# A change to a kernel

A Trainium2 kernel in Tile. Each change is traced through the code before it is run; then its result is given, and at the end why.

## The kernel

This version passes the check below. Parts that the changes do not touch are left out, as marked.

~~~python
import math
from contextlib import ExitStack
import concourse.bass as bass
import concourse.tile as tile
from concourse import mybir
from concourse.masks import make_identity
from concourse._compat import with_exitstack
F32 = mybir.dt.float32
BF16 = mybir.dt.bfloat16
I32 = mybir.dt.int32
U32 = mybir.dt.uint32
AF = mybir.ActivationFunctionType
ALU = mybir.AluOpType
AX = mybir.AxisListType
PSUM = bass.MemoryType.PSUM
DRAM = bass.MemoryType.DRAM
P = 128
C = 256
KC = C // P
N = 3125
NT = 25
NP = NT * P
BIG = 1e30
G = 4
GW = 8
GB = 64
GV = 4
NB = 5
KH = 32
HB = 3
HN = 3
SLOTS = [5, 6, 7, 8, 8, 9, 9, 10, 10, 11, 11, 12, 13, 13, 14, 15, 16, 17, 18, 20, 23, 27, 31, 26, 5]
BINS = 2 * KH + 1
BLOCKS = [(b * 512, min(512, NP - b * 512)) for b in range((NP + 511) // 512)]
def pool_of(tc, **kw):
    return tc.tile_pool(reuse_waits="tile", **kw)
# ... lines 37 to 43 left out
class Kernel:
# ... lines 45 to 47 left out
        self.const = ctx.enter_context(pool_of(tc, name="const", bufs=1))
        self.dram = ctx.enter_context(pool_of(tc, name="dram", bufs=1, space=DRAM))
        c = self.const
        self.ident = c.tile([P, P], F32, name="ident")
# ... lines 52 to 54 left out
        self.row = c.tile([P, P], F32, name="row")
        nc.gpsimd.iota(self.row, pattern=[[1, P]], base=0, channel_multiplier=0, allow_small_or_imprecise_dtypes=True)
        self.part = c.tile([P, 1], F32, name="part")
        nc.gpsimd.iota(self.part, pattern=[[0, 1]], base=0, channel_multiplier=1, allow_small_or_imprecise_dtypes=True)
        self.node = c.tile([P, NT], F32, name="node")
        nc.gpsimd.iota(self.node, pattern=[[P, NT]], base=0, channel_multiplier=1, allow_small_or_imprecise_dtypes=True)
        self.before = c.tile([P, P], F32, name="before")
        nc.vector.tensor_scalar(self.before, self.row, self.part, None, op0=ALU.is_lt)
        self.after = c.tile([P, P], F32, name="after")
        nc.vector.tensor_scalar(self.after, self.row, self.part, None, op0=ALU.is_gt)
# ... lines 65 to 72 left out
        self.xs = c.tile([P, NT, C], F32, name="xs")
# ... lines 74 to 79 left out
        src = bass.AP(tensor=ap.tensor, offset=ap.offset, ap=[[0, P], [1, width]])
# ... lines 81 to 87 left out
        with pool_of(tc, name=name + "_l", bufs=1) as lp, pool_of(tc, name=name + "_p", bufs=1, space=PSUM) as pp:
# ... lines 89 to 96 left out
    def stats(self, pool, src, t0, n, name):
        nc = self.nc
        mv = pool.tile([P, n, 2], F32, name=name + "_mv", bufs=NT // n)
# ... lines 100 to 103 left out
        rs = pool.tile([P, n], F32, name=name + "_rs", bufs=NT // n)
# ... lines 105 to 107 left out
    def norm(self, pool, z):
        for t0 in range(0, NT, NB):
            mv, rs = self.stats(pool, self.xs, t0, NB, "ln")
# ... lines 111 to 113 left out
    def transposed(self, psum, z, zT, then=None):
# ... lines 115 to 125 left out
    def scatter(self, table, idx, in_, group):
        i = self.nc.gpsimd.indirect_dma_start(
            out=table, out_offset=bass.IndirectOffsetOnAxis(ap=idx, axis=0), in_=in_, in_offset=None)
        self.tc.declare_no_dep(i.ins, group=group, reason="every edge or node has a row of its own")
        self.tc.add_to_no_dep_group(group, i.ins)
        return i
    def edges_by_destination(self, name, src_ap, dst_ap, E, zc):
        nc, tc = self.nc, self.tc
        L = Edges()
        T = L.T = (E + P - 1) // P
# ... lines 136 to 143 stand in the diff
        with pool_of(tc, name="s0", bufs=1) as sp:
            L.tab = sp.tile([P, T, 3], I32, name="tab")
            dst = sp.tile([P, T], I32, name="dst")
            src = sp.tile([P, T], I32, name="src")
            if rest:
                nc.vector.memset(dst[96:, :], NP - 1)
                nc.vector.memset(src[96:, :], 0)
# ... lines 151 to 165 left out
            with pool_of(tc, name="sp0", bufs=1, space=PSUM) as pp:
# ... lines 167 to 176 left out
                L.wrong = self.const.tile([1, 1], I32, name="wrong")
                nc.vector.tensor_copy(L.wrong, total)
            r = nc.values_load(L.wrong[0:1, 0:1], min_val=0, max_val=P)
# ... lines 180 to 186 stand in the diff
            L.all = self.dram.tile([P, T, 3], I32, name=name + "_all")
            nc.sync.dma_start(out=L.all, in_=L.tab)
            with pool_of(tc, name="bp", bufs=1, space=PSUM) as pp:
                for _ in self.bounds(L, sp, pp, table, dstf):
# ... lines 191 to 196 left out
    def counting_sort(self, L, src, dst, dstf):
        nc, tc = self.nc, self.tc
        T, Ep, name = L.T, L.Ep, L.name
        table = self.dram.tile([Ep, 3], I32, name=name + "_table")
        with pool_of(tc, name="s1", bufs=1) as sp, pool_of(tc, name="s2", bufs=2) as wp:
# ... lines 202 to 233 left out
                po = pp.tile([32, 1], F32, name="po")
# ... lines 235 to 247 left out
                    hp = pp.tile([32, G, P], F32, name="hp", bufs=1)
# ... lines 249 to 292 left out
        def exchange(src, dst, h, flip, in_psum=False):
# ... lines 294 to 331 left out
    def sort_packed(self, name, src_ap, dst_ap, E, zc):
        nc, tc = self.nc, self.tc
        L = Edges()
        T = L.T = E // P
        L.Ep = E
        L.name, L.zc, L.group, L.heads = name, zc, GB, 4
        self.edge_tiles(L)
        with ExitStack() as scope:
# ... lines 340 to 357 left out
            L.table = self.dram.tile([P, T], F32, name=name + "_dst")
            nc.sync.dma_start(out=L.table, in_=dstf)
            L.sources = self.dram.tile([P, T], I32, name=name + "_src")
            nc.sync.dma_start(out=L.sources, in_=ij[:, 0, :])
        return L
    def sorted_bounds(self, L, sp, pp):
        dstf = sp.tile([P, L.T], F32, name="dstf3")
        self.nc.sync.dma_start(out=dstf, in_=L.table)
        yield from self.bounds(L, sp, pp, L.table, dstf)
# ... lines 367 to 374 stand in the diff
        nc.vector.memset(dnext, -5.0)
        nc.sync.dma_start(out=dnext[: P - 1, :], in_=L.table[1:, 0:1])
        self.marks(L, sp, dstf, dnext)
    def bounds(self, L, sp, pp, table, dstf):
        nc, tc, T, Ep = self.nc, self.tc, L.T, L.Ep
        heads = pp.tile([P, P], F32, name="heads")
        nc.tensor.transpose(heads, dstf[:, 0:1].to_broadcast([P, P]), self.ident)
# ... lines 382 to 388 left out
        at = sp.tile([P, NT], I32, name="at")
# ... lines 390 to 407 left out
        nc.vector.tensor_scalar(nxt, self.row, 1.0, self.part, op0=ALU.add, op1=ALU.is_equal)
# ... lines 409 to 422 left out
        nc.vector.scalar_tensor_tensor(dump, self.node, float(Ep), first, op0=ALU.add, op1=ALU.subtract)
# ... lines 424 to 438 left out
        nc, const, T, zc, name = self.nc, self.const, L.T, L.zc, L.name
        L.first = const.tile([P, NT], I32, name=name + "_first")
        L.end = const.tile([P, NT], I32, name=name + "_end")
        L.dst0 = const.tile([P, 1], I32, name=name + "_dst0")
        L.Z = self.dram.tile([L.Ep + NP, zc], F32, name=name + "_Z")
# ... lines 444 to 447 left out
    def mark_tiles(self, L, pool):
        T, name = L.T, L.name
        L.keep = pool.tile([P, T], F32, name=name + "_keep")
        L.cont = pool.tile([P, 1], F32, name=name + "_cont")
        NG = (T + L.group - 1) // L.group
        L.penG = pool.tile([P, NG * L.heads * (L.group + 1) + 1], F32, name=name + "_penG")
        L.CM = pool.tile([P, P], F32, name=name + "_CM")
        L.fix = pool.tile([P, 1], I32, name=name + "_fix")
        L.penL = pool.tile([8, P + 1], F32, name=name + "_penL")
    def chain_marks(self, L, sp, dstf):
        nc, tc, T = self.nc, self.tc, L.T
        GW, GH = L.group, L.heads
# ... lines 460 to 469 left out
        with pool_of(tc, name="cmp", bufs=1, space=PSUM) as pp:
# ... lines 471 to 487 left out
        nc, tc, T = self.nc, self.tc, L.T
# ... lines 489 to 497 left out
        S = self.S = Rows()
        const = self.const
        NR = HB + NT
        S.src = const.tile([P, S.total], I32, name="r_src")
        S.pen = const.tile([P, S.total], F32, name="r_pen")
        S.at = const.tile([P, len(S.groups)], I32, name="r_at")
        S.id = const.tile([P, NT], I32, name="r_id")
        S.to = const.tile([P, HN, HB * P], F32, name="r_to")
        S.of = const.tile([P, HB, HN, P], F32, name="r_of")
        S.head = const.tile([P, HB], F32, name="r_head")
        S.many = const.tile([P, HN], F32, name="r_many")
        S.penH = const.tile([8, HB * P + 1], F32, name="r_penH")
        S.bad = const.tile([1, 1], I32, name="r_bad")
# ... lines 511 to 520 left out
        nc.vector.tensor_scalar(real, self.node, float(N), None, op0=ALU.is_lt)
        data = new([P, NT, 3], "r_data")
# ... lines 523 to 537 left out
        after, ones = new([P, P], "r_after", BF16), new([P, P], "r_ones", BF16)
# ... lines 539 to 569 left out
        at = keep.rearrange("p b t -> p (b t)").rearrange("p (t b) -> p t b", b=BINS)
# ... lines 571 to 576 left out
        table = self.dram.tile([NP, 3], F32, name="r_table")
# ... lines 578 to 586 left out
        fb = NT - HN
        nh = n[:, fb:]
        nc.vector.tensor_scalar(S.many, nh, 0.0, None, op0=ALU.is_gt)
# ... lines 590 to 592 left out
        ps = pp.tile([P, 2, HN], F32, name="r_small", bufs=1)
# ... lines 594 to 613 left out
        of = pp.tile([P, HB, 3], F32, name="r_small", bufs=1)
# ... lines 615 to 617 left out
        row = new([P, HB, 3], "r_row")
# ... lines 619 to 628 left out
        nc.vector.tensor_scalar(S.head, part, 0.0, None, op0=ALU.is_equal)
# ... lines 630 to 663 left out
        ps = pp.tile([1, 1], F32, name="r_small", bufs=1)
# ... lines 665 to 687 left out
        nc, tc, T = self.nc, self.tc, L.T
        table = self.dram.tile([NP, L.zc], F32, name=tag + "_D")
# ... lines 690 to 692 left out
        with pool_of(tc, name=tag + "z", bufs=1) as sp:
# ... lines 694 to 706 left out
        with pool_of(tc, name=tag + "aw", bufs=2) as sp:
# ... lines 708 to 716 left out
        nc, tc, T, Ep = self.nc, self.tc, L.T, L.Ep
# ... lines 718 to 723 left out
        with pool_of(tc, name=tag + "k", bufs=1) as kp:
# ... lines 725 to 736 left out
                zT = sp.tile([P, KC, NP], F32, name="zT")
# ... lines 738 to 779 left out
    def weigh(self, L, carry, vp, pp, t, n, l, g, H, dh):
        nc = self.nc
        W = H * (dh + 1)
        vals = lambda x: x.rearrange("p n (h d) -> p n h d", h=H)
        flat = lambda x: x.rearrange("p h n -> p (h n)")
        heads = lambda x: x.rearrange("p (h d) -> p h d", h=H)
        prev = None
        if carry is None:
            nc.vector.memset(l[:, :, 0:1], -BIG)
        else:
            nc.vector.tensor_copy(l[:, :, 0:1], carry[1])
        if n < GW:
            nc.vector.memset(l[:, :, n + 1 :], -BIG)
        o = t // GW * 8 * (GW + 1)
        n1 = H * (GW + 1)
        f = vp.tile([P, n1], F32, name="f")
        m = vp.tile([P, H, GW + 1], F32, name="m")
        nc.vector.tensor_tensor_scan(f, L.penG[:, o : o + n1], flat(l), -BIG, op0=ALU.add, op1=ALU.max)
        nc.vector.tensor_tensor_scan(
            flat(m)[:, ::-1], L.penG[:, o + 1 : o + 1 + n1][:, ::-1], f[:, ::-1], -BIG, op0=ALU.add, op1=ALU.max)
        d = vp.tile([P, H, GW + 1], F32, name="d")
        nc.vector.tensor_tensor(d, l, m, ALU.subtract)
        e = pp.tile([P, H, GW + 1], F32, name="e", bufs=1)
        nc.scalar.activation(e, d, AF.Exp)
        nc.scalar.copy(g[:, :n, W:].rearrange("p n h -> p h n"), m[:, :, 1 : n + 1])
        if carry is not None:
            prev = vp.tile([P, W], F32, name="acc")
            nc.vector.tensor_tensor(heads(prev), heads(carry[0]), e[:, :, 0:1].to_broadcast([P, H, dh + 1]), ALU.mult)
        for j0 in range(0, n, GV):
            k = min(GV, n - j0)
            v = pp.tile([P, GV, W], F32, name="v", bufs=1)
            nc.vector.tensor_tensor(
                vals(v)[:, :k], vals(g[:, j0 : j0 + k, :W]),
                e[:, :, j0 + 1 : j0 + k + 1].rearrange("p h n -> p n h").unsqueeze(3).to_broadcast([P, k, H, dh + 1]), ALU.mult)
            for j in range(k):
                to = g[:, j0 + j, :W]
                if prev is None:
                    nc.vector.tensor_copy(to, v[:, j, :])
                else:
                    nc.vector.scalar_tensor_tensor(
                        to, prev, L.keep[:, t + j0 + j : t + j0 + j + 1], v[:, j, :], op0=ALU.mult, op1=ALU.add)
                prev = to
        return prev, m[:, :, n : n + 1]
# ... lines 823 to 828 left out
        with pool_of(tc, name=tag + "n", bufs=3) as np_, pool_of(tc, name=tag + "np", bufs=1, space=PSUM) as pp:
# ... lines 830 to 861 left out
    def join_chunks(self, L, tag, OUT, R, mR, H, dh):
# ... lines 863 to 866 left out
        with pool_of(tc, name=tag + "j", bufs=1) as sp, pool_of(tc, name=tag + "jp", bufs=1, space=PSUM) as pp:
            F = sp.tile([P, W + H], F32, name="fixrow")
# ... lines 869 to 902 left out
        def load(w):
            self.nc.sync.dma_start(out=w[:, :, :Fh], in_=ap.rearrange("(k p) f -> p k f", p=P))
        return load
    def add_to_x(self, t, v):
        self.nc.vector.tensor_tensor(self.xs[:, t, :], self.xs[:, t, :], v, ALU.add)
# ... lines 908 to 916 left out
        with pool_of(tc, name="g0", bufs=1) as sp:
# ... lines 918 to 927 left out
        with pool_of(tc, name="g1", bufs=1) as sp:
            def load(w):
                for k in range(KC):
                    nc.sync.dma_start(
                        out=w[:, k, :C].rearrange("p (h d) -> p h d", h=8),
                        in_=a["L1_gnn_W"][:, k * P : (k + 1) * P, :].rearrange("h p d -> p h d"))
# ... lines 934 to 939 left out
        with pool_of(tc, name="g2", bufs=1) as sp:
# ... lines 941 to 954 left out
    def gnn3_edges(self, L):
        nc, tc, a, T, Ep = self.nc, self.tc, self.a, L.T, L.Ep
        H, dh = 8, 32
# ... lines 958 to 963 left out
        with pool_of(tc, name="g3t", bufs=1) as sp, pool_of(tc, name="g3tp", bufs=2, space=PSUM) as pp:
# ... lines 965 to 978 left out
            zT = sp.tile([P, KC, NP], F32, name="zT")
# ... lines 980 to 997 left out
            self.transposed(pp, z, zT, project)
        with pool_of(tc, name="g3k", bufs=1) as kp:
            R = kp.tile([P, W], F32, name="R")
            mR = kp.tile([P, H], F32, name="mR")
            we = kp.tile([P, KC, C], F32, name="we")
# ... lines 1003 to 1008 stand in the diff
                pairs = [(t, j) for t in range(0, T, GW) for j in range(0, min(GW, T - t), 2)]
                at, proj = {}, {}
                def project(i):
# ... lines 1012 to 1014 left out
                    n = min(GW, T - t)
                    if j == 0:
                        at[t] = vp.tile([P, GW, C], F32, name="at", bufs=2)
# ... lines 1018 to 1065 left out
        self.E = self.dram.tile([E, C], F32, name="E")
# ... lines 1067 to 1122 left out
    def gnn3_rows(self):
# ... lines 1124 to 1129 left out
        with pool_of(tc, name="r3t", bufs=1) as sp, pool_of(tc, name="r3tp", bufs=2, space=PSUM) as pp:
# ... lines 1131 to 1140 left out
            zT = sp.tile([P, KC, NP], F32, name="zT")
            def project(t):
                o = sp.tile([P, 4, C], F32, name="qskv", bufs=3)
                for i in (0, 2):
                    ps = pp.tile([P, 2, C], F32, name=f"ps{i}")
                    for k in range(KC):
                        nc.tensor.matmul(ps, zT[:, k, t * P : (t + 1) * P], w[:, k, i : i + 2, :], start=(k == 0), stop=(k == KC - 1))
                    nc.vector.tensor_tensor(o[:, i : i + 2, :], ps, b[:, i : i + 2, :], ALU.add)
                nc.vector.tensor_tensor(o[:, 1, :], o[:, 1, :], self.xs[:, t, :], ALU.add)
# ... lines 1150 to 1158 stand in the diff
        bo = f3.tile([8, C], F32, name="bo")
        nc.sync.dma_start(out=bo, in_=a["L3_ffn_bo"])
        self.bn3 = []
        EC = 16
        for i in "12":
            cols = self.columns(f3, [a[f"L3_ffn_{x}{i}"] for x in ("b", "g", "be", "m", "v")], EC, "bn" + i)
            b_, ga, be, m_, v_ = (cols[:, j * EC : (j + 1) * EC] for j in range(5))
            nc.scalar.activation(v_, v_, AF.Sqrt, bias=self.eps3)
            nc.vector.reciprocal(v_, v_)
            nc.vector.tensor_tensor(v_, v_, ga, ALU.mult)
            nc.vector.tensor_tensor(b_, b_, m_, ALU.subtract)
            nc.vector.tensor_tensor(b_, b_, v_, ALU.mult)
# ... lines 1171 to 1184 stand in the diff
                self.gather(qh[:, t, :], row_of(QX), S.id[:, fb + t : fb + t + 1])
# ... lines 1186 to 1231 stand in the diff
                    for b_ in range(HB):
                        nc.tensor.transpose(ps[:, b_ * P : (b_ + 1) * P], mh[:, b_, :], self.ident)
                    self.mT = vp.tile([H, HB * P], F32, name="mT", bufs=1)
                    nc.scalar.copy(self.mT, ps)
# ... lines 1236 to 1246 left out
                def scale():
                    v = sums[:, :, :C].rearrange("p b (h d) -> p b h d", h=H)
                    nc.vector.tensor_tensor(v, v, ms.unsqueeze(3).to_broadcast([P, HB, H, dh]), ALU.mult)
                    w_ = sums[:, :, C : C + H]
                    nc.vector.tensor_tensor(w_, w_, ms, ALU.mult)
                def total(t):
                    ps = misc([P, C + 2 * H])
# ... lines 1254 to 1259 stand in the diff
                n, t0 = len(u), u[0]
                mv = mvs.pop(t0)
                hold = {}
                def root():
                    rs = hold["rs"] = vp.tile([P, 4], F32, name="rs")
                    hold["z"] = vp.tile([P, 4, C], F32, name="z4", bufs=1)
                    nc.scalar.activation(rs[:, :n], mv[:, :n, 1], AF.Sqrt, bias=self.eps5)
                def norm(j):
                    rs, z = hold["rs"], hold["z"]
# ... lines 1269 to 1303 stand in the diff
                    k = min(2, n - j0)
# ... lines 1305 to 1319 stand in the diff
                light = i >= HB
# ... lines 1321 to 1328 stand in the diff
                    else:
                        x = qx if t < fb else qh[:, t - fb, :]
                        nc.scalar.copy(q_, x[:, :C])
# ... lines 1332 to 1340 stand in the diff
                nc.vector.tensor_tensor(k_, k_, q_.unsqueeze(1).to_broadcast([P, n, C]), ALU.mult)
                l = vp.tile([P, H, GW + 1], F32, name="l")
# ... lines 1343 to 1345 left out
                nc.vector.tensor_tensor(ln, ln, S.pen[:, o : o + n].unsqueeze(1).to_broadcast([P, H, n]), ALU.add)
# ... lines 1347 to 1368 left out
                was = acc if acc is not None else before
                if was is not None:
# ... lines 1371 to 1373 left out
                    nc.vector.tensor_tensor(heads(scaled), heads(was), e0.unsqueeze(2).to_broadcast([P, H, dh]), ALU.mult)
                    old = vp.tile([P, H], F32, name="old")
# ... lines 1376 to 1382 stand in the diff
                for j, x in enumerate(terms):
                    nc.tensor.matmul(acc, self.ident, x, start=(j == 0), stop=(j == len(terms) - 1))
                if last and not light:
                    nc.scalar.copy(sums[:, i, :C], acc)
                    nc.scalar.copy(sums[:, i, C : C + H], den)
                    nc.scalar.copy(mh[:, i, :], m)
                    if i == HB - 1:
                        todo += many_join()
                elif last:
                    def finish(t=t, den=den, acc=acc):
                        u = unit_of[t]
                        r = vp.tile([P, H], F32, name="r")
                        nc.vector.tensor_scalar(r, den, 1e-16, None, op0=ALU.add)
                        nc.vector.reciprocal(r, r)
                        nc.vector.tensor_tensor(heads(ys), heads(acc), r.unsqueeze(2).to_broadcast([P, H, dh]), ALU.mult)
                        nc.vector.tensor_tensor(self.xs[:, t, :], self.xs[:, t, :], ys, ALU.add)
                        if u[0] not in mvs:
# ... lines 1400 to 1412 stand in the diff
        w = s.shape[2]
        mx = pool.tile([P, n, 8], F32, name=tag + "_mx")
# ... lines 1415 to 1450 left out
    def experts(self, E, F, load1, load2, func, b1, g, zT, acc, tag, beside):
        nc, tc = self.nc, self.tc
        FC = F // P
        with pool_of(tc, name=tag + "b", bufs=1) as bp, pool_of(tc, name=tag + "bp", bufs=1, space=PSUM) as bpp, \
                pool_of(tc, name=tag + "w", bufs=2) as wp, pool_of(tc, name=tag + "h", bufs=2) as hp, \
                pool_of(tc, name=tag + "wp", bufs=3, space=PSUM) as pp:
            work = beside(bp, bpp)
            for e in range(E):
                w1 = wp.tile([P, KC, F], F32, name="w1")
                w2 = wp.tile([P, FC, C], F32, name="w2")
                load1(e, w1)
                load2(e, w2)
                for b0, n in BLOCKS:
                    hT = hp.tile([P, FC, 512], F32, name="hT")
                    for f in range(FC):
                        ps = pp.tile([P, 512], F32, name="ps1")
                        for k in range(KC):
                            nc.tensor.matmul(ps[:, :n], w1[:, k, f * P : (f + 1) * P], zT[:, k, b0 : b0 + n], start=(k == 0), stop=(k == KC - 1))
                        nc.scalar.activation(hT[:, f, :n], ps[:, :n], func, bias=b1[:, e * FC + f : e * FC + f + 1])
                    for i in range(n // P):
                        t = b0 // P + i
                        po = pp.tile([P, C], F32, name="ps2")
                        for f in range(FC):
                            nc.tensor.matmul(po, hT[:, f, i * P : (i + 1) * P], w2[:, f, :], start=(f == 0), stop=(f == FC - 1))
                        nc.vector.scalar_tensor_tensor(acc[:, t, :], po, g(e, t), acc[:, t, :], op0=ALU.mult, op1=ALU.add)
                    for _ in range(6):
                        next(work, None)
            for _ in work:
                pass
# ... lines 1480 to 1504 left out
    def ffn0(self, beside):
        nc, tc, a = self.nc, self.tc, self.a
        E, F = 16, 512
# ... lines 1508 to 1516 left out
    def routed_experts(self, sp, z, ix, pr, beside):
        nc, tc, a = self.nc, self.tc, self.a
        E, F, TS = 16, 512, 256
        FC = F // P
# ... lines 1521 to 1595 left out
        NI = TS // P
# ... lines 1597 to 1650 left out
    def ffn1(self, beside):
        nc, tc, a = self.nc, self.tc, self.a
        E, F = 8, 512
        FC = F // P
# ... lines 1655 to 1681 left out
            def index(e, per, k, i0):
                t = sp.tile([P, 1], I32, name=f"idx{i0}_{e}_{k}")
                f = sp.tile([P, 1], F32, name=f"idf{i0}_{e}_{k}")
                nc.vector.tensor_scalar(f, ixf[:, 0, e : e + 1], float(per), float(k * P), op0=ALU.mult, op1=ALU.add)
                nc.vector.tensor_tensor(t, f, self.part, ALU.add)
                return t
# ... lines 1688 to 1713 left out
    def ffn2(self, L):
        nc, tc, a, T, Ep = self.nc, self.tc, self.a, L.T, L.Ep
        E, F, H, dh = 4, 512, 4, 4
        FC = F // P
# ... lines 1718 to 1724 left out
        with pool_of(tc, name="f2", bufs=1) as sp:
# ... lines 1726 to 1730 left out
            every = lambda i: rows[:, i, :].unsqueeze(1).to_broadcast([P, NT, S])
# ... lines 1732 to 1746 left out
            zT = sp.tile([P, KC, NP], F32, name="zT")
            with pool_of(tc, name="f2z", bufs=1) as zp, pool_of(tc, name="f2tp", bufs=3, space=PSUM) as pp:
# ... lines 1749 to 1751 left out
                def project(t):
                    ps = pp.tile([P, S + 2 * H], F32, name="hps")
                    for k in range(KC):
                        nc.tensor.matmul(ps, zT[:, k, t * P : (t + 1) * P], w[:, k, :], start=(k == 0), stop=(k == KC - 1))
                    nc.scalar.copy(vals(hs[:, t : t + 1, :W])[:, 0, :, :dh], ps[:, :S].rearrange("p (h d) -> p h d", h=H))
                    nc.vector.tensor_copy(hs[:, t, W:], ps[:, S : S + H])
                    nc.vector.tensor_copy(D[:, t, :H], ps[:, S + H :])
                self.transposed(pp, z, zT, project)
# ... lines 1760 to 1765 stand in the diff
                    tc.manual_schedule(engines={mybir.EngineType.DVE, mybir.EngineType.Activation}):
                ad = ep.tile([P, T, L.zc], F32, name="ad")
                self.spread(L, D, ad, H, "f2")
                units = [(e, b0, n) for e in range(E) for b0, n in BLOCKS]
                weights = {}
                def expert(e, b0, n):
# ... lines 1772 to 1778 left out
                    hT = wp.tile([P, FC, 512], F32, name="hT")
# ... lines 1780 to 1784 left out
                    for i in range(n // P):
                        po = pp.tile([P, C], F32, name="ps2")
# ... lines 1787 to 1792 left out
                        if i % 2 or i == n // P - 1:
                            at = b0 + i // 2 * 2 * P
# ... lines 1795 to 1873 left out
    def ffn3_edges(self):
        nc, tc, a = self.nc, self.tc, self.a
        E, EC = 8, 16
        with pool_of(tc, name="f3", bufs=1) as sp:
# ... lines 1878 to 1896 left out
            with pool_of(tc, name="f3w", bufs=2) as wp, pool_of(tc, name="f3h", bufs=2) as hp, \
                    pool_of(tc, name="f3wp", bufs=3, space=PSUM) as pp:
                for e in range(E):
# ... lines 1900 to 1904 left out
                    for b0, n in BLOCKS:
                        cur, at = zT, b0
                        for l in range(2):
                            hT = hp.tile([P, KC, 512], F32, name=f"hT{l}")
                            for f in range(KC):
# ... lines 1910 to 1912 left out
                                c0 = e * KC + f
                                nc.scalar.activation(hT[:, f, :n], ps[:, :n], AF.Relu, bias=bn[l][1][:, c0 : c0 + 1], scale=bn[l][0][:, c0 : c0 + 1])
                            cur, at = hT, 0
                        for i in range(n // P):
                            t = b0 // P + i
                            po = pp.tile([P, C], F32, name="ps2")
                            for k in range(KC):
# ... lines 1920 to 1961 stand in the diff
        nc.sync.dma_start(out=self.out[:full].rearrange("(t p) c -> p t c", p=P), in_=self.xs[:, : NT - 1, :])
        nc.sync.dma_start(out=self.out[full:], in_=self.xs[: N - full, NT - 1, :])
@with_exitstack
# ... lines 1965 to 1972 stand in the diff
            B = k.sort_packed("B", a["L2_ffn_edge_index"][0], a["L2_ffn_edge_index"][1], 65536, 4)
        k.ffn0(lambda sp, pp: k.sorted_bounds(B, sp, pp))
        k.gnn1(A)
        k.ffn1(lambda sp, pp: k.rows(A, a["src"], 50000, sp, pp))
        k.gnn2(A)
    k.ffn2(B)
    r = tc.nc.values_load(k.S.bad[0:1, 0:1], min_val=0, max_val=P)
    with tc.If(r > 0) as way:
        k.gnn3_edges(A)
# ... lines 1982 to 1990 stand in the diff
    import concourse.bacc as _bacc
    from concourse.bass_utils import run_bass_kernel_spmd as _run
# ... lines 1993 to 2003 left out
~~~

## The check

Each version is built for the chip and then run in the instruction-level simulator with its race detector on. The run must end, and the outputs must be finite and agree with the reference within bounds. A version can fail by a data race, a semaphore race, a deadlock, NaN or inf, wrong values, a read of memory that it has not written, or a refusal by the build. The simulator fills memory that was never written with NaN and refuses most reads of bytes that still belong to an earlier tile. Tile gives a tile its slot at its first write; tiles of one tag take their slots in the order in which the code first writes them, while other ready work may be reordered; a deadlock over slots is found when the kernel is built. The race detector takes semaphore waits and drains, with what follows from them, as order. Queue order serves between TensorE's matmuls and transposes, except in the row-tile case below; on another engine it does not order a compute instruction's write after an earlier compute instruction's read, whatever the distance. It also counts as data races, when nothing orders them, two engines on one PSUM bank and 32-partition quadrant, reads included; two matmuls from different row tiles of one tiling mode into one bank and quadrant; and two Pool instructions in which different Q7 cores both read or both write the same 16 partitions, the cores being counted from each operand's start partition. A wait on an engine's compute instruction covers its earlier compute instructions. Most reads of SBUF or PSUM bytes last written under another tensor's name are refused, padding included.

## Change 1, to the kernel above

~~~diff
--- before.py
+++ after.py
@@ -136,8 +136,8 @@
         Ep = L.Ep = T * P
         L.name, L.zc, L.group, L.heads = name, zc, GW, 8
         self.edge_tiles(L)
-        self.mark_tiles(L, self.const)
-        L.src = self.const.tile([P, T], I32, name=name + "_src")
+        self.mark_tiles(L, self.lists)
+        L.src = self.lists.tile([P, T], I32, name=name + "_src")
         L.firstf = self.const.tile([P, NT], F32, name=name + "_firstf")
         L.deg = self.const.tile([P, NT], F32, name=name + "_deg")
         full, rest = divmod(E, T)
@@ -180,7 +180,7 @@
             with tc.If(r > 0):
                 self.counting_sort(L, src, dst, dstf)
             nc.vector.tensor_copy(dstf, L.tab[:, :, 1])
-            table = self.dram.tile([P, T], F32, name=name + "_dst")
+            table = L.table = self.dram.tile([P, T], F32, name=name + "_dst")
             nc.sync.dma_start(out=table, in_=dstf)
             nc.vector.tensor_copy(L.src, L.tab[:, :, 0])
             nc.vector.tensor_copy(L.dst0, L.tab[:, 0, 1:2])
@@ -367,8 +367,6 @@
     def sorted_marks(self, L, pool, sp):
         nc = self.nc
         self.mark_tiles(L, pool)
-        L.src = pool.tile([P, L.T], I32, name=L.name + "_src")
-        nc.sync.dma_start(out=L.src, in_=L.sources)
         dstf = sp.tile([P, L.T], F32, name="dstf4")
         nc.sync.dma_start(out=dstf, in_=L.table)
         dnext = sp.tile([P, 1], F32, name="dnext")
@@ -1003,6 +1001,8 @@
             nc.sync.dma_start(out=we, in_=a["L3_gnn_We"].rearrange("(k p) f -> p k f", p=P))
             tab = kp.tile([P, T, 3], I32, name="tab")
             nc.sync.dma_start(out=tab, in_=L.all)
+            with pool_of(tc, name="g3m", bufs=1) as mp:
+                self.sorted_marks(L, kp, mp)
             rows = OUT[:Ep].rearrange("(p t) w -> p t w", p=P)
             with pool_of(tc, name="g3v", bufs=3) as vp, pool_of(tc, name="g3vp", bufs=1, space=PSUM) as pp, \
                     tc.manual_schedule(engines={mybir.EngineType.DVE, mybir.EngineType.Activation}):
@@ -1150,9 +1150,8 @@
                 nc.sync.dma_start(out=QX[t * P : (t + 1) * P], in_=o[:, :2, :])
                 nc.sync.dma_start(out=KV[t * P : (t + 1) * P], in_=o[:, 2:, :])
             self.transposed(pp, z, zT, project)
-        f3 = self.f3 = self.tc_scope.enter_context(pool_of(tc, name="f3", bufs=1))
-        self.zT3 = f3.tile([P, KC, NP], F32, name="zT")
-        self.g3 = f3.tile([P, NT, 8], F32, name="g")
+        scope = ExitStack()
+        f3 = scope.enter_context(pool_of(tc, name="f3", bufs=1))
         wr = f3.tile([P, KC, 8], F32, name="gw")
         nc.sync.dma_start(out=wr, in_=a["L3_ffn_Wr"].rearrange("(k p) e -> p k e", p=P))
         br = self.bcast_row(f3, a["L3_ffn_br"], 8, "gb")
@@ -1171,14 +1170,15 @@
             nc.vector.tensor_tensor(b_, b_, be, ALU.add)
             self.bn3.append((v_, b_))
         fb = NT - HN
-        order = list(range(HB)) + [HB + t for t in [fb - 1] + list(range(fb, NT)) + list(range(fb - 2, -1, -1))]
+        units = [list(range(t, t + 4)) for t in range(0, fb - 2, 4)] + [[fb - 2, fb - 1], [NT - 1, fb], [fb + 1]]
+        order = [HB + t for u in units[:-3] for t in u] + list(range(HB)) + [HB + t for u in units[-3:] for t in u]
         steps = [(i, s0, n, g) for i in order for g, (i_, s0, n) in enumerate(S.groups) if i_ == i]
         pairs = [(q, j) for q, (_, _, n, _) in enumerate(steps) for j in range(0, n, 2)]
         first_pair = [pairs.index((q, 0)) for q in range(len(steps))]
-        units = [[0]] + [list(range(t, t + 4)) for t in range(1, NT, 4)]
         unit_of = {t: u for u in units for t in u}
         M0 = -0.1 * BIG
         with pool_of(tc, name="r3v", bufs=2) as vp, pool_of(tc, name="r3vp", bufs=2, space=PSUM) as pp, \
+                pool_of(tc, name="r3w", bufs=4) as wp, pool_of(tc, name="r3h", bufs=2) as hp, \
                 tc.manual_schedule(engines={mybir.EngineType.DVE, mybir.EngineType.Activation, mybir.EngineType.PE, mybir.EngineType.Pool}):
             qh = vp.tile([P, HN, 2 * C], F32, name="qh", bufs=1)
             for t in range(HN):
@@ -1186,46 +1186,50 @@
             sums = vp.tile([P, HB, C + 2 * H], F32, name="many", bufs=1)
             mh = vp.tile([P, HB, H], F32, name="manym", bufs=1)
             tot = vp.tile([P, HN, C + 2 * H], F32, name="tot", bufs=1)
-            got, todo, done, mvs = {}, [], set(), {}
-            qs = pp.tile([P, 2, C], F32, name="qs", bufs=1)
-            accs = pp.tile([P, 2, C], F32, name="accs", bufs=1)
+            got, todo, done, mvs, joined = {}, [], set(), {}, set()
+            qa = pp.tile([P, 2, C], F32, name="qa", bufs=1)
+            q_, acc_ = qa[:, 0, :], qa[:, 1, :]
             small = pp.tile([P, 512], F32, name="small", bufs=1)
             n1 = H * (GW + 1)
             es = [small[:, i * n1 : (i + 1) * n1].rearrange("p (h n) -> p h n", h=H) for i in range(2)]
             ms = small[:, 2 * n1 : 2 * n1 + HB * H].rearrange("p (b h) -> p b h", h=H)
             ys = small[:, C:]
-            turns = dict(q=0)
-            misc = lambda shape: pp.tile(shape, F32, name=f"misc{shape[0]}_{shape[-1]}_{len(shape)}", tag="misc")
+            misc = lambda shape: pp.tile(shape, F32, name=f"misc{shape[0]}_{shape[-1]}_{len(shape)}", tag="misc", bufs=1)
             def fetch(q):
                 if q >= len(steps):
                     return
                 i, s0, n, g = steps[q]
                 kv = vp.tile([P, GW, 2, C], F32, name="kv", bufs=3)
-                e = vp.tile([P, GW, C], F32, name="e_", bufs=3)
+                e = vp.tile([P, GW, C], F32, name="e_", bufs=2)
                 qx = None
                 if s0 == 0 and HB <= i < HB + fb:
-                    qx = vp.tile([P, 2 * C], F32, name="qx", bufs=3)
+                    qx = vp.tile([P, 2 * C], F32, name="qx", bufs=2)
                     self.gather(qx, row_of(QX), S.id[:, i - HB : i - HB + 1])
                 self.gather(e[:, :n, :].rearrange("p n c -> p (n c)"), self.E, S.at[:, g : g + 1])
                 for j in range(n):
                     o = S.start[i] + s0 + j
                     self.gather(kv[:, j].rearrange("p i c -> p (i c)"), row_of(KV), S.src[:, o : o + 1])
                 got[q] = kv, e, qx
-            copies = {}
+            copies, room = {}, [0.0]
             def ahead(p):
                 if p >= len(pairs):
                     return
                 q, j = pairs[p]
                 n = min(2, steps[q][2] - j)
-                pe = pp.tile([P, 2, C], F32, name="pe", bufs=3)
+                pe = pp.tile([P, 2, C], F32, name="pe", bufs=2)
                 nc.scalar.copy(pe[:, :n, :], got[q][1][:, j : j + n, :])
                 copies[p] = pe
             def add(q, j):
                 n = min(2, steps[q][2] - j)
+                room[0] += n * 1.05
+                while slots and room[0] > 0:
+                    room[0] -= slot()
+                if not slots:
+                    room[0] = 0.0
                 p = first_pair[q] + j // 2
                 kv = got[q][0][:, j : j + n]
                 nc.vector.tensor_tensor(kv, kv, copies.pop(p)[:, :n, :].unsqueeze(2).to_broadcast([P, n, 2, C]), ALU.add)
-                ahead(p + 3)
+                ahead(p + 2)
             def many_join():
                 def turn():
                     ps = misc([H, HB * P])
@@ -1254,6 +1258,7 @@
                     for b_ in range(HB):
                         nc.tensor.matmul(ps, S.of[:, b_, t, :], sums[:, b_, :], start=(b_ == 0), stop=(b_ == HB - 1))
                     nc.scalar.copy(tot[:, t, :], ps)
+                    joined.add(t)
                     nc.vector.tensor_scalar(tot[:, t, C + H :], tot[:, t, C + H :], S.many[:, t : t + 1], M0, op0=ALU.add, op1=ALU.max)
                 return [turn, chain, back, scale] + [lambda t=t: total(t) for t in range(HN)]
             def next_layer(u):
@@ -1269,35 +1274,38 @@
                     if j == 0:
                         nc.vector.reciprocal(rs[:, :n], rs[:, :n])
                     nc.vector.tensor_scalar(
-                        z[:, j, :], self.xs[:, t0 + j, :], mv[:, j, 0:1], rs[:, j : j + 1], op0=ALU.subtract, op1=ALU.mult)
+                        z[:, j, :], self.xs[:, u[j], :], mv[:, j, 0:1], rs[:, j : j + 1], op0=ALU.subtract, op1=ALU.mult)
                 def turn(j):
                     z = hold["z"]
                     ps = misc([P, KC, P])
                     for k in range(KC):
                         nc.tensor.transpose(ps[:, k, :], z[:, j, k * P : (k + 1) * P], self.ident)
-                    nc.scalar.copy(self.zT3[:, :, (t0 + j) * P : (t0 + j + 1) * P], ps)
+                    if j == 0:
+                        hold["zT"] = vp.tile([P, KC, 4 * P], F32, name="zT3", bufs=3)
+                    nc.scalar.copy(hold["zT"][:, :, j * P : (j + 1) * P], ps)
                 def logits():
                     ps = misc([P, 4, H])
                     for j in range(n):
                         for k in range(KC):
                             nc.tensor.matmul(
-                                ps[:, j, :], self.zT3[:, k, (t0 + j) * P : (t0 + j + 1) * P], wr[:, k, :], start=(k == 0), stop=(k == KC - 1))
-                    nc.vector.tensor_tensor(self.g3[:, t0 : t0 + n, :], ps[:, :n, :], br.unsqueeze(1).to_broadcast([P, n, H]), ALU.add)
+                                ps[:, j, :], hold["zT"][:, k, j * P : (j + 1) * P], wr[:, k, :], start=(k == 0), stop=(k == KC - 1))
+                    hold["g"] = g = vp.tile([P, 4, H], F32, name="g4", bufs=3)
+                    nc.vector.tensor_tensor(g[:, :n, :], ps[:, :n, :], br.unsqueeze(1).to_broadcast([P, n, H]), ALU.add)
                 def soft():
-                    g = self.g3[:, t0 : t0 + n, :]
+                    g = hold["g"][:, :n, :]
                     m = hold["m"] = vp.tile([P, 4], F32, name="gm")
                     nc.vector.tensor_reduce(m[:, :n], g, AX.X, ALU.max)
                     nc.vector.tensor_tensor(g, g, m[:, :n].unsqueeze(2).to_broadcast([P, n, H]), ALU.subtract)
                     nc.scalar.activation(g, g, AF.Exp)
                 def soft2():
-                    g, m = self.g3[:, t0 : t0 + n, :], hold["m"]
+                    g, m = hold["g"][:, :n, :], hold["m"]
                     nc.vector.tensor_reduce(m[:, :n], g, AX.X, ALU.add)
                     nc.vector.reciprocal(m[:, :n], m[:, :n])
                     nc.vector.tensor_tensor(g, g, m[:, :n].unsqueeze(2).to_broadcast([P, n, H]), ALU.mult)
                 def weights():
                     ps = misc([H, 4, P])
                     for j in range(n):
-                        nc.tensor.transpose(ps[:, j, :], self.g3[:, t0 + j, :], self.ident)
+                        nc.tensor.transpose(ps[:, j, :], hold["g"][:, j, :], self.ident)
                     gT = hold["gT"] = vp.tile([H, 4, P], F32, name="gT", bufs=1)
                     nc.scalar.copy(gT[:, :n, :], ps[:, :n, :])
                 def bias(j0):
@@ -1305,15 +1313,85 @@
                     ps = misc([P, 2, C])
                     for j in range(k):
                         nc.tensor.matmul(ps[:, j, :], hold["gT"][:, j0 + j, :], bo, start=True, stop=True)
-                    x = self.xs[:, t0 + j0 : t0 + j0 + k, :]
-                    nc.vector.tensor_tensor(x, x, ps[:, :k, :], ALU.add)
+                    for j in range(k):
+                        self.add_to_x(u[j0 + j], ps[:, j, :])
                 return [root] + [lambda j=j: norm(j) for j in range(n)] + [lambda j=j: turn(j) for j in range(n)] + \
-                    [logits, soft, soft2, weights] + [lambda j=j: bias(j) for j in range(0, n, 2)]
+                    [logits, soft, soft2, weights] + [lambda j=j: bias(j) for j in range(0, n, 2)] + \
+                    [lambda: slots.extend(experts(u, hold))]
+            slots, behind, later, weights_of = [], [], [], {}
+            E = 8
+            def load(i):
+                if i >= len(units) * E // 2 or i in weights_of:
+                    return
+                weights_of[i] = []
+                for e in (i * 2 % E, i * 2 % E + 1):
+                    w = wp.tile([P, 3, KC, C], F32, name="w")
+                    for k, x in enumerate(("W1", "W2", "Wo")):
+                        nc.sync.dma_start(out=w[:, k], in_=a["L3_ffn_" + x][e].rearrange("(k p) f -> p k f", p=P))
+                    weights_of[i].append(w)
+            def experts(u, hold):
+                n = len(u) * P
+                at = units.index(u) * E // 2
+                for pair in range(E // 2):
+                    es_ = (2 * pair, 2 * pair + 1)
+                    h = {}
+                    def product(e, l, f, pair=pair, h=h):
+                        if l == 0 and f == 0:
+                            load(at + pair + e % 2)
+                        w = weights_of[at + pair][e % 2]
+                        if f == 0:
+                            h[e, l] = hp.tile([P, KC, 4 * P], F32, name=f"hT{l}")
+                        x = hold["zT"] if l == 0 else h[e, 0]
+                        ps = pp.tile([P, 4 * P], F32, name="fp", bufs=3)
+                        for k in range(KC):
+                            nc.tensor.matmul(ps[:, :n], w[:, l, k, f * P : (f + 1) * P], x[:, k, :n], start=(k == 0), stop=(k == KC - 1))
+                        return ps
+                    def relu(ps, e, l, f, h=h):
+                        c = e * KC + f
+                        nc.scalar.activation(h[e, l][:, f, :n], ps[:, :n], AF.Relu, bias=self.bn3[l][1][:, c : c + 1], scale=self.bn3[l][0][:, c : c + 1])
+                    def result(e, j0, pair=pair, h=h):
+                        w = weights_of[at + pair][e % 2]
+                        ps = pp.tile([P, 4 * P], F32, name="fp", bufs=3)
+                        for j in range(j0, min(j0 + 2, len(u))):
+                            for k in range(KC):
+                                nc.tensor.matmul(
+                                    ps[:, (j - j0) * C : (j - j0 + 1) * C], h[e, 1][:, k, j * P : (j + 1) * P], w[:, 2, k, :],
+                                    start=(k == 0), stop=(k == KC - 1))
+                        return ps
+                    def weigh(ps, e, j0):
+                        for j in range(j0, min(j0 + 2, len(u))):
+                            x = self.xs[:, u[j], :]
+                            nc.vector.scalar_tensor_tensor(
+                                x, ps[:, (j - j0) * C : (j - j0 + 1) * C], hold["g"][:, j, e : e + 1], x, op0=ALU.mult, op1=ALU.add)
+                        if e == E - 1 and j0 + 2 >= len(u):
+                            later.extend(u)
+                    for l in range(2):
+                        for e in es_:
+                            for f in range(KC):
+                                yield n / 512 * 1.75, lambda e=e, l=l, f=f, g=product: g(e, l, f), lambda ps, e=e, l=l, f=f, g=relu: g(ps, e, l, f)
+                    for e in es_:
+                        for j0 in range(0, len(u), 2):
+                            yield min(2, len(u) - j0) * 0.87, lambda e=e, j0=j0, g=result: g(e, j0), lambda ps, e=e, j0=j0, g=weigh: g(ps, e, j0)
+            def slot():
+                cost, make, read = slots.pop(0)
+                behind.append((make(), read))
+                if len(behind) > 2:
+                    ps, read = behind.pop(0)
+                    read(ps)
+                return cost
+            def results_out():
+                if later:
+                    t = later.pop(0)
+                    n = min(P, N - t * P)
+                    nc.gpsimd.indirect_dma_start(
+                        out=self.out, out_offset=bass.IndirectOffsetOnAxis(ap=S.id[:n, t : t + 1], axis=0),
+                        in_=self.xs[:n, t, :], in_offset=None)
+            load(0)
             fetch(0)
             fetch(1)
-            for p in range(3):
+            for p in range(2):
                 ahead(p)
-            m = den = acc = before = q_ = None
+            m = den = acc = before = None
             added = 0
             for st, (i, s0, n, g_) in enumerate(steps):
                 kv, e_, qx = got[st]
@@ -1321,8 +1399,6 @@
                 t = i - HB
                 last = s0 + n == S.sizes[i]
                 if s0 == 0:
-                    q_ = qs[:, turns["q"] % 2, :]
-                    turns["q"] += 1
                     if not light:
                         for j in range(HN):
                             nc.tensor.matmul(q_, S.to[:, j, i * P : (i + 1) * P], qh[:, j, :C], start=(j == 0), stop=(j == HN - 1))
@@ -1332,9 +1408,11 @@
                         nc.scalar.copy(self.xs[:, t, :], x[:, C:])
                     m = den = acc = before = None
                     if light and t >= fb:
-                        assert len(todo) <= 1 or t > fb
+                        assert joined == set(range(HN))
                         m, den, before = tot[:, t - fb, C + H :], tot[:, t - fb, C : C + H], tot[:, t - fb, :C]
                 fetch(st + 2)
+                results_out()
+                room[0] += 1.5
                 for j in range(added, n, 2):
                     add(st, j)
                 k_ = kv[:, :n, 0, :]
@@ -1376,7 +1454,7 @@
                     nc.vector.tensor_tensor(old, den, e0, ALU.mult)
                     nc.vector.tensor_tensor(new, new, old, ALU.add)
                 den = new
-                acc = accs[:, st % 2, :]
+                acc = acc_
                 terms = [kv[:, j, 1, :] for j in range(n)]
                 if was is not None:
                     terms.insert(0, scaled)
@@ -1400,13 +1478,22 @@
                             mvs[u[0]] = vp.tile([P, 4, 2], F32, name="mv", bufs=3)
                         st_ = vp.tile([P, 6], F32, name="st")
                         nc.vector.bn_stats(st_, self.xs[:, t, :])
-                        nc.vector.bn_aggr(mvs[u[0]][:, t - u[0], :], st_)
+                        nc.vector.bn_aggr(mvs[u[0]][:, u.index(t), :], st_)
                         done.add(t)
                         if done.issuperset(u):
                             todo.extend(next_layer(u))
                     todo.insert(0, finish)
-            while todo:
-                todo.pop(0)()
+            while todo or slots or behind or later:
+                if todo:
+                    todo.pop(0)()
+                for _ in range(2):
+                    if slots:
+                        slot()
+                if behind and not slots and not todo:
+                    ps, read = behind.pop(0)
+                    read(ps)
+                results_out()
+        scope.close()
     def top2(self, pool, s, E, g, tag):
         nc = self.nc
         n = s.shape[1]
@@ -1760,6 +1847,8 @@
                 nc.sync.dma_start(out=HT.rearrange("(t p) c -> p t c", p=P), in_=hs)
             with pool_of(tc, name="f2m", bufs=1) as mp:
                 self.sorted_marks(L, sp, mp)
+                L.src = sp.tile([P, T], I32, name=L.name + "_src")
+                nc.sync.dma_start(out=L.src, in_=L.sources)
             with pool_of(tc, name="f2e", bufs=1) as ep, pool_of(tc, name="f2v", bufs=2) as vp, \
                     pool_of(tc, name="f2w", bufs=2) as wp, pool_of(tc, name="f2wp", bufs=3, space=PSUM) as pp, \
                     pool_of(tc, name="f2fp", bufs=1, space=PSUM) as fp, \
@@ -1920,42 +2009,6 @@
                                 nc.tensor.matmul(po, cur[:, k, i * P : (i + 1) * P], w[2][:, k, :], start=(k == 0), stop=(k == KC - 1))
                             nc.vector.scalar_tensor_tensor(
                                 self.xs[:, t, :], po, g[:, t, e : e + 1], self.xs[:, t, :], op0=ALU.mult, op1=ALU.add)
-    def ffn3_rows(self):
-        nc, tc, a = self.nc, self.tc, self.a
-        E = 8
-        with pool_of(tc, name="f3w", bufs=1) as wp, pool_of(tc, name="f3h", bufs=2) as hp, \
-                pool_of(tc, name="f3wp", bufs=3, space=PSUM) as pp:
-            w = wp.tile([P, E, 3, KC, C], F32, name="w")
-            for e in range(E):
-                for i, x in enumerate(("W1", "W2", "Wo")):
-                    nc.sync.dma_start(out=w[:, e, i], in_=a["L3_ffn_" + x][e].rearrange("(k p) f -> p k f", p=P))
-            for t0 in list(range(NT - 4, 0, -4)) + [0]:
-                m = 4 if t0 else 1
-                for e in range(E):
-                    cur, at, n = self.zT3, t0 * P, m * P
-                    for l in range(2):
-                        hT = hp.tile([P, KC, 512], F32, name=f"hT{l}")
-                        for f in range(KC):
-                            ps = pp.tile([P, 512], F32, name="ps1")
-                            for k in range(KC):
-                                nc.tensor.matmul(ps[:, :n], w[:, e, l, k, f * P : (f + 1) * P], cur[:, k, at : at + n], start=(k == 0), stop=(k == KC - 1))
-                            c0 = e * KC + f
-                            nc.scalar.activation(hT[:, f, :n], ps[:, :n], AF.Relu, bias=self.bn3[l][1][:, c0 : c0 + 1], scale=self.bn3[l][0][:, c0 : c0 + 1])
-                        cur, at = hT, 0
-                    for i in range(m):
-                        t = t0 + i
-                        po = pp.tile([P, C], F32, name="ps2")
-                        for k in range(KC):
-                            nc.tensor.matmul(po, cur[:, k, i * P : (i + 1) * P], w[:, e, 2, k, :], start=(k == 0), stop=(k == KC - 1))
-                        nc.vector.scalar_tensor_tensor(
-                            self.xs[:, t, :], po, self.g3[:, t, e : e + 1], self.xs[:, t, :], op0=ALU.mult, op1=ALU.add)
-                for t in range(t0, t0 + m):
-                    n = min(P, N - t * P)
-                    i = nc.gpsimd.indirect_dma_start(
-                        out=self.out, out_offset=bass.IndirectOffsetOnAxis(ap=self.S.id[:n, t : t + 1], axis=0),
-                        in_=self.xs[:n, t, :], in_offset=None)
-                    tc.declare_no_dep(i.ins, group="r_out", reason="every node has a row of its own")
-                    tc.add_to_no_dep_group("r_out", i.ins)
     def store(self):
         full = N // P * P
         nc = self.nc
@@ -1965,8 +2018,8 @@
 def tile_kernel(ctx: ExitStack, tc: tile.TileContext, a, out):
     k = Kernel(tc, ctx, a, out)
     k.start_features(50000)
-    A = k.edges_by_destination("A", a["src"], a["dst"], 50000, 8)
-    with pool_of(tc, name="z", bufs=1) as zp:
+    with pool_of(tc, name="lists", bufs=1) as k.lists, pool_of(tc, name="z", bufs=1) as zp:
+        A = k.edges_by_destination("A", a["src"], a["dst"], 50000, 8)
         k.z = zp.tile([P, NT, C], F32, name="z")
         with pool_of(tc, name="s4", bufs=1) as k.sort_pool, pool_of(tc, name="sortp", bufs=1, space=PSUM) as k.sort_psum:
             k.gnn0(A)
@@ -1982,9 +2035,7 @@
         k.ffn3_edges()
         k.store()
     with way.Else():
-        with ExitStack() as k.tc_scope:
-            k.gnn3_rows()
-            k.ffn3_rows()
+        k.gnn3_rows()
 _OUT = ((N, C), "float32")
 def kernel(**inputs):
     import numpy as _np
~~~

### Trace

1. Hunks in the diff's order.
 - `edges_by_destination`: the mark tiles and `L.src` move from `self.const` to `self.lists`; the DRAM tile `table` is also kept as `L.table`.
 - `sorted_marks`: the `L.src` tile and its load are dropped. They reappear in `ffn2`.
 - `gnn3_edges`: marks are rebuilt into `kp`, with scratch pool `g3m`.
 - `gnn3_rows`: `f3` becomes local; `zT3` and `g3` are no longer whole-run tiles; units and order change; pools `r3w` (bufs=4) and `r3h` (bufs=2) are new.
 - PSUM: `qs` and `accs` merge into `qa`, `misc` gets bufs=1, `pe` bufs=2, and `fp` is new with bufs=3.
 - Expert work becomes a queue `slots` with a delay list `behind`; `results_out` scatters the rows.
 - `ffn3_rows` goes; the main function opens `lists` and drops `tc_scope`.

2. Are the moved lists still live where read? `k.lists` is open from `edges_by_destination` through `gnn2`. After that `gnn3_edges` calls `self.sorted_marks(L, kp, mp)`, and `mark_tiles` recreates `keep`, `cont`, `penG`, `CM`, `fix` and `penL` in `kp`. Its input `L.table` is in `self.dram`, written by `nc.sync.dma_start(out=table, in_=dstf)`. Source indices there come from `tab`, loaded from `L.all`. The body of `marks` is left out, but the printed calls supply every name.

3. Do the PSUM banks fit in `r3vp`? `qa` 1 (2*256*4 = 2048 bytes), `small` 1, `misc` 1, `pe` 2, `fp` 3: eight banks in all. It fits exactly.

4. Sharing one bank between `q_` and `acc_`: a matmul with `start=True` into `acc_` clears written-bits over the bank, but, as the Trainium skill's PSUM page states, not data. The `q_` sum is closed by `stop=(j == HN - 1)` before `acc_` is started. Both are slices of one tile, so Tile orders engines on that bank. The deferred `finish` reads `acc`, now a single buffer, so it must be popped before the next step's matmul into it. The pops are in left-out lines 1347 to 1368, ahead of that matmul; this one stays unproved.

5. Units by hand: fb = 22. `range(0, 20, 4)` gives five units of four, then [20, 21], [24, 22], [23]: 25 tiles, each once. The order puts the three heavy rows after tile 19, then 20, 21, 24, 22, 23. Tiles 24, 22 and 23 need `joined == {0,1,2}`. Tiles 20 and 21 have 23 and 27 slots, so 3 + 4 = 7 steps for seven join closures, besides leftover ones. The pop rate is left out; the old assertion needed a similar list emptied within tile 21's four steps, so the new spacing looks looser.

6. Weight loads: `load(at + pair + e % 2)` fetches pair p+1 when the odd expert of pair p starts. Four `w` slots of 6144 bytes hold pairs p and p+1; pair p-1's matmuls were already issued. Indices run from 0 to 31, and `load(32)` returns at its guard. This closes.

7. Is the `fp` depth right? `slot()` appends `make()`'s tile and, when `len(behind) > 2`, reads the oldest. After slot k the list holds k-1 and k, so reads 0 to k-2 are issued. When slot m is made, two tiles are unread and the third buffer is free. So three buffers suffice, and at that moment only reads up to m-3 have been issued in the code.

8. That lag against producers of `h`, first for four-tile units. Slots in a pair: 0-3 are l=0 (e0 f0, e0 f1, e1 f0, e1 f1), 4-7 are l=1 in the same order, and 8 onward are results.
 - Slot 4 reads `h[e0, 0]`, written by the relus of 0 and 1; reads ≤ 1 are issued.
 - Slot 6 needs 2 and 3; reads ≤ 3 are issued.
 - Slot 8 (e0, j0=0) needs 4 and 5; reads ≤ 5 are issued.
 - Slots 8 and 9 belong to e0 (j0 = 0, 2), so e1's first result is slot 10 and needs 6 and 7; reads ≤ 7 are issued.
 The fit is exact, with no spare slot.

9. The same for unit [20, 21]. `for j0 in range(0, len(u), 2)` yields j0 = 0 only, so e0's result is slot 8 and e1's is slot 9. After slot 8 is made, `behind` is [6, 7, 8]; slot 6 is popped and read, leaving [7, 8]. Slot 9's `make` then issues `h[e, 1][:, k, j * P : (j + 1) * P]` for k = 0 and 1 with e = e1. Half k = 0 was written by slot 6's relu. Half k = 1 is written by slot 7's relu, `nc.scalar.activation(h[e, l][:, f, :n], ...)` with f = 1, which is still in `behind`. That relu is issued only after slot 9's matmuls.

10. Does anything drain `behind` in between? The main loop calls only `slot()`. The tail drains outside it only under `if behind and not slots and not todo`; between slots 8 and 9 of a pair `slots` is not empty, since `slots.extend(experts(u, hold))` adds a whole unit. Could Tile correct it? It takes dependencies from the traced order, so the late relu becomes a write after the read, and PE and Activation are in the manual schedule anyway.

11. What lies in that half? `hT1` has bufs=2, and the new tile took its slot at slot 6's relu. Its k = 1 half has not been written under this tile; the bytes belong to the previous `hT1` tile in that slot, two experts earlier. The simulator refuses such a read. The same occurs for [24, 22] and [23], in every pair.

12. Remaining places. `zT3` and `g4` have three slots, so a lag of three units would lock; `room` earns 1.05 per edge slot plus 1.5 per step against about 84 for a four-tile unit. From the printed `SLOTS`, unit 0's work ends before unit 3's `turn(0)`, and later units seem to keep pace, though the heavy sizes are left out. `results_out` drops the no-dependency group, which only adds order. `later.extend(u)` follows the last `weigh`. The `z` pool is now open during the sort; that space total cannot be formed from the printed lines.

13. Weighing. The early matmul read in short units is certain on every schedule once the `Else` branch runs. A slot deadlock or a failed assertion would come sooner, at build, but neither follows from the printed lines. The forecast is a refused read of another tile's data at unit [20, 21], slot 9 of its first pair.

Verdict before the run: it reads memory that it has not written, or goes out of bounds (chance of passing: 6 in 100).

### Result

The version read memory that it had not written, or went out of bounds.

~~~text
RuntimeError: Attempt to read data for sbuf tensor hT1_50738 (id: 5763) accessed memory that's potentially conflicting with
  - hT1_50206 (line 1343, id: 5690)
~~~

## Trying a fix

Step 9 found it: the refused `hT1_50738` is an `h[e, 1]` whose k = 1 half still belongs to `hT1_50206`, its slot's earlier tile. The repair must issue slot 7's read before slot 9's matmuls. Doing so in `result` for short units leaves the four-tile lag alone.

~~~diff
--- before.py
+++ after.py
@@ -1351,4 +1351,8 @@
                         nc.scalar.activation(h[e, l][:, f, :n], ps[:, :n], AF.Relu, bias=self.bn3[l][1][:, c : c + 1], scale=self.bn3[l][0][:, c : c + 1])
                     def result(e, j0, pair=pair, h=h):
+                        if e % 2 and len(u) <= 2:
+                            while len(behind) > 1:
+                                ps, read = behind.pop(0)
+                                read(ps)
                         w = weights_of[at + pair][e % 2]
                         ps = pp.tile([P, 4 * P], F32, name="fp", bufs=3)
~~~

At slot 9 of a short pair `behind` is [7, 8]. The patch reads 7, so both halves of the odd expert's `hT1` are written first. Slot 8 stays behind, and after the append the list holds two, so three `fp` buffers still suffice. One activation moves earlier; no tile or byte is added, so a slot deadlock is unlikely. The main risk is the unproved order of `finish` against the next matmul into the single `acc_`, which only the values would show. Chance of passing: 84 in 100.

The patched version passed the check.

The pass confirms that reading slot 7 ahead of slot 9 closes the refused read, and that the single `acc_` gives right values in the simulator; it was not run on a chip. The patch cures the fault. It gives up one slot of lag at the odd expert's first result in units of one or two tiles. Popping in `slot()` before `make()` whenever two entries wait in `behind` should mend it too, with one slot less lag in every unit. `gnn3_edges` is not shown tested.

## Why change 1 failed

The deciding rule is that Tile takes dependencies from the traced order, so a relu issued after the matmul that reads its half becomes a write after a read. Before the change, `ffn3_rows` issued each relu right after its product, with no list between them. A chip would multiply old activations, giving wrong sums (not run).

The trace in hindsight. Steps 8 and 9 decided it and hold. Recounts agree: 8 units, 25 tiles, 32 weight pairs, 8 banks, about 84 per four-tile unit.

Step 2 rested on the unprinted body of `marks`, step 4 on the unprinted pops, step 5 on the pop rate, and step 12 on the sizes of the heavy rows and an unformed space total. The build finished and reached this read, so slot deadlock, space and the `joined` assertion are settled for the failing version; the patched version's pass settles them for its own order. The ordering doubt about `acc` is settled in the simulator by that pass, since the patch does not touch it.

Line 1343, counted from the hunk headers, is the `hp.tile` call in `product`, so the failing run took the `Else` branch and `gnn3_edges` did not run in it; its rebuilt marks stay untested there.

To carry over. When a queue delays the consumer of each product by a fixed count, recount the distance from each write to its first dependent read for the shortest unit as well as the full one, and check whether the delayed write is issued before or after the new product.
